# A change to a kernel

A Trainium2 kernel in raw Bass. Each change is traced through the code before it is run; then its result is given, and at the end why.

## The inputs

From the reference program:

~~~python
kernel_name = 'mk_xattn_ffn_d2_seqx_r8_8498e5'
~~~

The reference program's inputs, by name, type and shape:

~~~text
x: float32 [16, 128, 256]
ctx_1024: float32 [16, 128, 128]
fside_BxSx2_0: float32 [16, 128, 2]
mask_BxS2_bf1: bool [16, 128]
L0_xattn_Wq: float32 [256, 256]
L0_xattn_Wkv: float32 [128, 512]
L0_xattn_Wout: float32 [256, 256]
L0_xattn_bout: float32 [256]
L0_ffn_down_w: float32 [256, 128]
L0_ffn_down_b: float32 [128]
L0_ffn_up_w: float32 [128, 256]
L0_ffn_up_b: float32 [256]
L0_ffn_router_w: float32 [256, 8]
L0_ffn_router_b: float32 [8]
L0_ffn_shared_w1: float32 [128, 128]
L0_ffn_shared_b1: float32 [128]
L0_ffn_shared_w2: float32 [128, 128]
L0_ffn_shared_b2: float32 [128]
L0_ffn_core_w: float32 [256, 256]
L0_ffn_core_b: float32 [256]
L0_ffn_e0_w1: float32 [128, 128]
L0_ffn_e0_b1: float32 [128]
L0_ffn_e0_w2: float32 [128, 128]
L0_ffn_e0_b2: float32 [128]
L0_ffn_e1_w1: float32 [128, 256]
L0_ffn_e1_b1: float32 [256]
L0_ffn_e1_w2: float32 [256, 128]
L0_ffn_e1_b2: float32 [128]
L0_ffn_e2_w1: float32 [128, 384]
L0_ffn_e2_b1: float32 [384]
L0_ffn_e2_w2: float32 [384, 128]
L0_ffn_e2_b2: float32 [128]
L0_ffn_e3_w1: float32 [128, 512]
L0_ffn_e3_b1: float32 [512]
L0_ffn_e3_w2: float32 [512, 128]
L0_ffn_e3_b2: float32 [128]
L0_ffn_e4_w1: float32 [128, 128]
L0_ffn_e4_b1: float32 [128]
L0_ffn_e4_w2: float32 [128, 128]
L0_ffn_e4_b2: float32 [128]
L0_ffn_e5_w1: float32 [128, 256]
L0_ffn_e5_b1: float32 [256]
L0_ffn_e5_w2: float32 [256, 128]
L0_ffn_e5_b2: float32 [128]
L0_ffn_e6_w1: float32 [128, 384]
L0_ffn_e6_b1: float32 [384]
L0_ffn_e6_w2: float32 [384, 128]
L0_ffn_e6_b2: float32 [128]
L0_ffn_e7_w1: float32 [128, 512]
L0_ffn_e7_b1: float32 [512]
L0_ffn_e7_w2: float32 [512, 128]
L0_ffn_e7_b2: float32 [128]
L1_xattn_Wq: float32 [256, 2048]
L1_xattn_Wk: float32 [128, 1024]
L1_xattn_Wv: float32 [128, 1024]
L1_xattn_Wo: float32 [2048, 256]
L1_ffn_w_gating: float32 [2, 256, 1024]
L1_ffn_w_linear: float32 [1024, 256]
~~~

## The kernel

This version passes the check below. Parts that the changes do not touch are left out, as marked.

~~~python
from contextlib import ExitStack
import numpy as np
import concourse.bass as bass
from concourse import mybir
ALU = mybir.AluOpType
ACT = mybir.ActivationFunctionType
AX_X = mybir.AxisListType.X
F32 = mybir.dt.float32
F32R = mybir.dt.float32r
BF16 = mybir.dt.bfloat16
FP16 = mybir.dt.float16
FP8 = mybir.dt.float8e4
# ... lines 13 to 15 left out
P = 128
BATCHES = 16
GB = 4
GROUPS = BATCHES // GB
GT = GB * P
D = 256
# ... lines 22 to 25 left out
H0, HD0 = 32, 8
SLOT = 64
STACK = 48
MAXROW = 48
QSTACK = MAXROW + 3
HT4 = 4
NE = 4
VW = HD0 + 1
# ... lines 34 to 40 left out
NHT = len(HT)
# ... lines 42 to 51 left out
def program(nc, a, out):
    keep, front = ExitStack(), ExitStack()
    def sb(name, shape, dt, to=keep):
        return to.enter_context(nc.sbuf_tensor(name, shape, dt))
# ... lines 56 to 59 left out
    for name, n_cols in (("down", DK * P), ("core", DK * D), ("up", D), ("w1", (NHT + 1) * P), ("w2", (NHT + 1) * P),
                         ("qk", H1 * DK * P)):
# ... lines 62 to 74 left out
    t.before = sb("before", [P, EXPERTS, EXPERTS], F32)
# ... lines 76 to 90 left out
    t.cos = sb("cos", [P, BATCHES, 4], F32, front)
    t.sin = sb("sin", [P, BATCHES, 4], F32, front)
    t.stack = sb("stack", [P, 2 * H0, SLOT], BF16, front)
    t.values = [sb(f"values{i}", [P, H0, 3, VW], BF16, front) for i in range(2)]
# ... lines 95 to 111 left out
class Signals:
    def __init__(self, nc, tag):
        self.nc, self.tag, self.all = nc, tag, []
        self.stack = ExitStack()
    def __call__(self, name):
        s = self.stack.enter_context(self.nc.semaphore(f"{self.tag}_{name}"))
        self.all.append(s)
        return s
    def clear(self):
# ... lines 121 to 123 left out
        self.stack.close()
def bc(ap, shape):
    return ap.to_broadcast(shape)
# ... lines 127 to 132 left out
def ln_root(dve, t, s_ln):
    n = 2 * GB
    dve.wait_ge(s_ln, n)
    dve.tensor_scalar(t.var[:], t.moments[:, :, 1], EPS, None, ALU.add).then_inc(s_ln, 1)
# ... lines 137 to 142 left out
    dve.tensor_scalar(t.rstd[:].bitcast(I32), t.ln_a[:].bitcast(I32), -1.0, float(0x5F3759DF),
                      ALU.mult, ALU.add).then_inc(s_ln, 1)
    dve.tensor_scalar(t.var[:], t.var[:], -0.5, None, ALU.mult).then_inc(s_ln, 1)
    n += 2
    for _ in range(3):
        dve.wait_ge(s_ln, n)
        dve.tensor_tensor(t.ln_a[:], t.rstd[:], t.rstd[:], ALU.mult).then_inc(s_ln, 1)
        dve.wait_ge(s_ln, n + 1)
        dve.tensor_tensor(t.ln_b[:], t.ln_a[:], t.var[:], ALU.mult).then_inc(s_ln, 1)
        dve.wait_ge(s_ln, n + 2)
        dve.scalar_tensor_tensor(t.rstd[:], t.ln_b[:], 1.5, t.rstd[:], ALU.add, ALU.mult).then_inc(s_ln, 1)
        n += 3
def ln_scale(dve, t, x, s_ln):
    dve.wait_ge(s_ln, LN_READY[0] - 1)
    for b in range(GB):
        dve.tensor_scalar(t.ln[:, b, :], x[:, b, :], t.moments[:, b, 0:1], t.rstd[:, b:b + 1],
                          ALU.subtract, ALU.mult).then_inc(s_ln, 1)
# ... lines 160 to 164 left out
class Banks:
    def __init__(self, t, sem, names, banks=range(8)):
# ... lines 167 to 181 left out
    def wait_filled(self, eng, name):
        b, n = self.place[name]
        eng.wait_ge(self.filled[b], n + 1)
    def empty(self, last, name):
        last.then_inc(self.emptied[self.place[name][0]], 1)
    def wait_emptied(self, eng, name):
        b, n = self.place[name]
        eng.wait_ge(self.emptied[b], n + 1)
# ... lines 190 to 193 left out
def cols(parts, start, n):
    return [p[:, start:start + n] for p in parts]
class RingBanks:
# ... lines 197 to 208 left out
    fill, wait_filled, empty, wait_emptied = Banks.fill, Banks.wait_filled, Banks.empty, Banks.wait_emptied
def rope_attention(nc, a, t, out):
    work = ExitStack()
    def sb(name, shape, dt):
        return work.enter_context(nc.sbuf_tensor("ra_" + name, shape, dt))
# ... lines 214 to 216 left out
    w.cos, w.sin = sb("cos", [P, GB, 4], F32), sb("sin", [P, GB, 4], F32)
    w.xt = [[sb(f"xt_{n}{i}", [P, 3 * P], F32R) for n in ("hi", "lo")] for i in range(2)]
    w.qkv = [sb(f"qkv{i}", [P, 3 * D], F32) for i in range(2)]
    w.rot = sb("rot", [P, 2 * H0, 4, 2], F32)
    w.by_cos, w.by_sin = sb("by_cos", [P, 2 * H0, 4, 2], F32), sb("by_sin", [P, 2 * H0, 4, 2], F32)
    w.rest = w.by_cos[:].rearrange("p h a j -> p (h a j)")
    w.vrest = w.by_sin[:, 0:H0].rearrange("p h a j -> p h (a j)")
    w.part = [sb(f"part{n}", [P, 2 * H0, HD0], BF16) for n in (1, 2, 3)]
    w.k_t = [sb(f"k_t{i}", [P, H0 // 2, P], BF16) for i in range(2)]
    w.q_t = [sb(f"q_t{i}", [P, H0 // 2, P], BF16) for i in range(2)]
    w.top, w.top_rest = sb("top", [P, H0], F32), sb("top_rest", [P, H0], F32)
    w.probs = [sb(f"probs{i}", [P, BANK], F32) for i in range(NE)]
    w.probs_hi = [sb(f"probs_hi{i}", [P, BANK], FP16) for i in range(NE)]
    w.probs_lo = [sb(f"probs_lo{i}", [P, BANK], FP16) for i in range(NE)]
    w.mixed = sb("mixed", [P, H0, VW], F32)
    w.inv = sb("inv", [P, H0], F32)
# ... lines 233 to 240 left out
def rope_steps(nc, a, t, w, out, first):
    sem = Signals(nc, "ra")
    filling, draining = isinstance(first, int) and first == 0, isinstance(first, int) and first == BATCHES
    P_, R_, T_, E_, O_ = range(5)
    TILES = H0 // HT4
    def on(s, stage):
        return (not filling or s >= stage) and (not draining or s < stage)
    def nth(s, stage):
        return sum(on(i, stage) for i in range(s))
    def here(s, stage):
        return s >= 0 and on(s, stage)
    ps = RingBanks(t, sem, range(6))
    mix_bank = t.bank[6:8]
    any_p = on(0, P_)
    s_x = sem("x_and_context_loaded")
    s_tab = sem("rope_tables_copied")
    s_ln = sem("ln_steps")
    s_res = [sem("even_x_loaded"), sem("odd_x_loaded")]
    s_store = [sem("even_x_stored"), sem("odd_x_stored")]
    s_bias = sem("bout_added")
    s_xhi = sem("xt_hi_ready")
    s_rope, s_split, s_vsplit = sem("rope_steps"), sem("split_steps"), sem("value_split_steps")
# ... lines 263 to 283 stand in the diff
            def stacked(name, s, half, src):
                ps.claim(pe, (name, s, half))
                o = ps[(name, s, half)][:].bitcast(BF16).rearrange("p (u k) -> p u k", k=P)
                for u in range(8):
                    h = src + 2 * (8 * half + u)
                    last = pe.transpose(o[:, u, :], t.stack[:, h:h + 2, :].rearrange("p h r -> p (h r)"), t.ident16[:])
                ps.fill(last, (name, s, half))
# ... lines 291 to 297 stand in the diff
                if i == 0 and here(s - 2, R_):
                    pe.wait_ge(s_vsplit, 4 * nth(s - 2, R_) + 4)
                v = t.values[(s + 1) % 2][:].rearrange("p h n d -> p h (n d)")
                for j, h in enumerate(heads(i)):
                    o = mix_bank[half][:, (h % 16) * 3 * VW:(h % 16 + 1) * 3 * VW]
                    pe.matmul(o, w.probs_hi[n % NE][:, j * P:(j + 1) * P], v[:, h, :],
                              start=(i % 4 == 0 and j == 0), stop=False, skip_group_check=True)
                    last = pe.matmul(o[:, 0:2 * VW], w.probs_lo[n % NE][:, j * P:(j + 1) * P], v[:, h, 0:2 * VW],
                                     start=False, stop=True, skip_group_check=True)
                last.then_inc(s_mix, 1)
            def scores(name, s, i, q_t, k_t, rows):
                ps.claim(pe, (name, s, i))
                for j, h in enumerate(heads(i)):
                    r, u = SLOT * (h % 2), h // 2
                    k, q = k_t[r:r + rows, u, :], q_t[r:r + rows, u, :]
                    last = pe.matmul(ps[(name, s, i)][:, j * P:(j + 1) * P], k if name == "score" else q,
                                     q if name == "score" else k, start=True, stop=True)
                ps.fill(last, (name, s, i))
            def top(s, i):
                if on(s, T_):
                    if i == 0 and here(s - 1, R_):
                        ps.wait_emptied(pe, ("qT", s - 1, 1))
                        ps.wait_emptied(pe, ("qT", s - 1, 0))
                        ps.wait_emptied(pe, ("kT", s - 1, 0))
                        ps.wait_emptied(pe, ("kT", s - 1, 1))
                    scores("top", s, i, w.q_t[s % 2], w.k_t[s % 2], STACK)
            def score(s, i):
                if on(s, E_):
                    if i == 0 and here(s - 1, T_):
                        ps.wait_emptied(pe, ("qmT", s - 1, 0))
                        ps.wait_emptied(pe, ("qmT", s - 1, 1))
                    scores("score", s, i, w.q_t[(s + 1) % 2], w.k_t[(s + 1) % 2], QSTACK)
            def project_x(s):
                pe.wait_ge(s_ln, LN_READY[s])
                pe.wait_ge(s_x, 32)
                ps.claim(pe, ("xt", s))
                o = ps[("xt", s)]
                for k in range(DK):
                    pe.transpose(o[:, k * P:(k + 1) * P], t.ln[:, s, k * P:(k + 1) * P], t.ident[:])
                ps.fill(pe.transpose(o[:, 2 * P:3 * P], t.ctx[:, s, :], t.ident[:]), ("xt", s))
            def project_qkv(s):
                ps.wait_emptied(pe, ("xt", s))
                ps.claim(pe, ("q", s))
                for k in range(DK):
                    last = split_matmul(pe, ps[("q", s)][:, 0:D], cols(w.xt[s % 2], k * P, P),
                                        cols((t.hi["wq"], t.lo["wq"]), k * D, D), k == 0, k == DK - 1)
                ps.fill(last, ("q", s))
                ps.claim(pe, ("kv", s))
# ... lines 346 to 393 stand in the diff
                n = nth(s, O_)
                if n >= 2:
                    sp.wait_ge(s_store[n % 2], 16 * (n // 2))
                sp.dma_start(w.res[n % 2][:], a["x"][bass.ds(first + s - O_, 1)].rearrange("b p d -> (b p) d")).then_inc(s_res[n % 2], 16)
            if any_p:
                rows = bass.ds(first, GB)
                sp.dma_start(t.x[:], a["x"][rows].rearrange("b p d -> p b d")).then_inc(s_x, 16)
                sp.dma_start(t.ctx[:], a["ctx_1024"][rows].rearrange("b p d -> p b d")).then_inc(s_x, 16)
            steps = [s for s in range(GB) if on(s, O_)]
            for s in steps[0:1]:
                load_res(s)
            for s in steps:
                n = nth(s, O_)
                if s + 1 in steps:
                    load_res(s + 1)
                ps.wait_emptied(sp, ("out", s))
                sp.dma_start(out[bass.ds(first + s - O_, 1)].rearrange("b p d -> (b p) d"), w.res[n % 2][:]).then_inc(s_store[n % 2], 16)
            for par in range(2):
                if len(steps) > par:
                    sp.wait_ge(s_store[par], 16 * ((len(steps) - par + 1) // 2))
        @block.scalar
        def _(act):
            def evacuate(s, names):
                for name, to in names:
                    for half in range(2):
                        ps.wait_filled(act, (name, s, half))
                        ps.empty(act.activation(to[:, 8 * half:8 * half + 8, :].rearrange("p u k -> p (u k)"),
                                                ps[(name, s, half)][:].bitcast(BF16), ACT.Copy), (name, s, half))
            def exponentials(s, i):
# ... lines 423 to 429 stand in the diff
                ps.empty(act.activation(w.probs_hi[n % NE][:], ps[("score", s, i)][:], ACT.Exp,
                                        scale=HD0 ** -0.5), ("score", s, i))
            def xt_hi(s):
                ps.wait_filled(act, ("xt", s))
                act.activation(w.xt[s % 2][0][:], ps[("xt", s)][:, 0:3 * P], ACT.Copy).then_inc(s_xhi, 1)
            def qkv_out(s):
                ps.wait_filled(act, ("q", s))
                if here(s - 1, R_):
                    act.wait_ge(s_rope, 4 * nth(s - 1, R_) + 4)
                    act.wait_ge(s_vsplit, 4 * nth(s - 1, R_) + 4)
                ps.empty(act.activation(w.qkv[s % 2][:, 0:D], ps[("q", s)][:, 0:D], ACT.Copy), ("q", s))
                ps.wait_filled(act, ("kv", s))
                ps.empty(act.activation(w.qkv[s % 2][:, D:3 * D], ps[("kv", s)][:], ACT.Copy), ("kv", s))
            for s in range(GB):
                for i in range(TILES):
                    if on(s, E_):
                        exponentials(s, i)
                    if on(s, O_) and i == 1:
                        ps.wait_filled(act, ("at", s))
# ... lines 449 to 468 stand in the diff
            if r_steps:
                n, tables = len(r_steps), bass.ds(first + r_steps[0] - R_, len(r_steps))
                pool.tensor_copy(w.cos[:, 0:n, :], t.cos[:, tables, :]).then_inc(s_tab, 1)
                pool.tensor_copy(w.sin[:, 0:n, :], t.sin[:, tables, :]).then_inc(s_tab, 1)
# ... lines 473 to 500 stand in the diff
                        pool.wait_ge(s_stack, 7 * n)
# ... lines 502 to 522 stand in the diff
                    pool.wait_ge(s_vsplit, 4 * n + 3)
                    pool.tensor_tensor(parts[:, :, 2, 0:HD0], w.vrest, parts[:, :, 1, 0:HD0], ALU.subtract).then_inc(s_vsplit, 1)
            if r_steps:
                pool.wait_ge(s_vsplit, 4 * len(r_steps))
        @block.vector
        def _(dve):
            def xt_lo(s):
                dve.wait_ge(s_xhi, nth(s, P_) + 1)
                ps.empty(dve.tensor_tensor(w.xt[s % 2][1][:], ps[("xt", s)][:, 0:3 * P],
                                           w.xt[s % 2][0][:].bitcast(F32), ALU.subtract), ("xt", s))
            def restack(s, copies):
                q = t.stack[:, 0:H0, 0:STACK].rearrange("p h (n d) -> p h n d", d=HD0)
                k = t.stack[:, H0:2 * H0, 0:STACK].rearrange("p h (n d) -> p h n d", d=HD0)
                for of_q, n, at_, step, of in copies:
                    to, src = (q, w.part[of][:, 0:H0, :]) if of_q else (k, w.part[of][:, H0:2 * H0, :])
                    dve.tensor_copy(to[:, :, at_:at_ + step * (n - 1) + 1:step, :],
                                    src.unsqueeze(2).to_broadcast([P, H0, n, HD0])).then_inc(s_stack, 1)
            for s in range(GB):
                m, o = nth(s, T_), nth(s, O_)
                if on(s, O_):
                    if here(s - 1, O_):
                        ps.wait_filled(dve, ("at", s - 1))
                    for half in range(2):
                        if here(s - 1, E_):
                            dve.wait_ge(s_mix, TILES * nth(s - 1, E_) + TILES // 2 * (half + 1))
                        if o:
                            dve.wait_ge(s_att, 2 * o)
                        dve.tensor_reduce(w.mixed[:, 16 * half:16 * half + 16, :],
                                          mix_bank[half][:, 0:16 * 3 * VW].rearrange("p (h n d) -> p h d n", n=3, d=VW),
                                          AX_X, ALU.add).then_inc(s_sum, 1)
                    dve.wait_ge(s_sum, 2 * o + 2)
                    dve.reciprocal(w.inv[:], w.mixed[:, :, HD0]).then_inc(s_att, 1)
                    dve.wait_ge(s_att, 2 * o + 1)
                    dve.tensor_tensor(w.att[:].rearrange("p (h d) -> p h d", d=HD0), w.mixed[:, :, 0:HD0],
                                      w.inv[:].unsqueeze(2).to_broadcast([P, H0, HD0]), ALU.mult).then_inc(s_att, 1)
# ... lines 558 to 605 stand in the diff
class Routing:
    def __init__(self, nc, t, sem, ps, group):
        self.t, self.ps = t, ps
        self.work = ExitStack()
        def sb(name, shape, dt):
            return self.work.enter_context(nc.sbuf_tensor(tag("ro_", group) + name, shape, dt))
        E = EXPERTS
        self.xf = sb("xf", [P, DK, GT], F32)
        self.gx = self.xf[:].rearrange("p k n -> p (k n)")
        self.xt = [sb(f"xt_{n}", [P, DK * GT], F32R) for n in ("hi", "lo")]
# ... lines 616 to 648 left out
    def split_x(self, dve):
        for k in range(DK):
# ... lines 651 to 654 left out
            self.ps.empty(dve.tensor_tensor(self.xt[1][:, part], self.ps[("next_xt", k)][:], self.xt[0][:, part].bitcast(F32),
                                            ALU.subtract), ("next_xt", k))
    def multiply(self, pe):
        E, ps, t = EXPERTS, self.ps, self.t
# ... lines 659 to 671 left out
    def gelus(self, act):
        t, ps = self.t, self.ps
        ps.wait_filled(act, ("h",))
        ps.empty(act.activation(self.gh[:], ps[("h",)][:], ACT.Gelu, bias=t.bias_cols[:, BIAS_DOWN:BIAS_DOWN + 1]), ("h",))
# ... lines 676 to 679 left out
    def split_gelu_h(self, dve):
# ... lines 681 to 683 left out
        dve.tensor_tensor(self.t.gelu_h[1][:], self.gh[:], self.t.gelu_h[0][:].bitcast(F32), ALU.subtract).then_inc(self.s_ghp, 1)
    def split_gelu_x(self, dve):
# ... lines 686 to 688 left out
        dve.tensor_tensor(self.t.gelu_x[1][:], self.gx, self.t.gelu_x[0][:].bitcast(F32), ALU.subtract).then_inc(self.s_gxp, 1)
# ... lines 690 to 693 left out
    def over_e(self, m):
        return m[:].unsqueeze(2).to_broadcast([P, GB, EXPERTS])
    def gates_1(self, dve):
        E, ps, logit = EXPERTS, self.ps, self.logit
        ps.wait_filled(dve, ("router",))
        ps.empty(dve.tensor_tensor(logit[:], ps[("router",)][:, 0:GB * E].rearrange("p (b e) -> p b e", e=E),
                                   self.t.router_bias[:].unsqueeze(1).to_broadcast([P, GB, E]), ALU.add), ("router",))
        ps.wait_emptied(dve, ("router",))
        self.step(dve, dve.reduce_max(self.mx[:], logit[:], AX_X))
        self.step(dve, dve.tensor_tensor(logit[:], logit[:], self.over_e(self.mx), ALU.subtract))
# ... lines 704 to 706 left out
    def gates_2(self, dve):
        E, step, gate, logit = EXPERTS, self.step, self.gate, self.logit
        dve.wait_ge(self.s_exp, 1)
        step(dve, dve.reduce_sum(self.tot[:], self.weight[:], AX_X))
        step(dve, dve.reciprocal(self.tot[:], self.tot[:]))
        step(dve, dve.tensor_tensor(gate[:], self.weight[:], self.over_e(self.tot), ALU.mult))
        step(dve, dve.reduce_max(self.mx[:], gate[:], AX_X))
        step(dve, dve.tensor_tensor(logit[:], gate[:], self.over_e(self.mx), ALU.subtract))
        mine = gate[:].unsqueeze(3).to_broadcast([P, GB, E, E])
        other = gate[:].unsqueeze(2).to_broadcast([P, GB, E, E])
        step(dve, dve.tensor_tensor(self.above[:], other, mine, ALU.is_gt))
        step(dve, dve.tensor_tensor(self.ties[:], other, mine, ALU.is_equal))
        step(dve, dve.tensor_tensor(self.ties[:], self.ties[:], self.t.before[:].unsqueeze(1).to_broadcast([P, GB, E, E]), ALU.mult))
        step(dve, dve.tensor_tensor(self.above[:], self.above[:], self.ties[:], ALU.add))
        step(dve, dve.reduce_sum(self.rank[:], self.above[:], AX_X))
# ... lines 722 to 724 left out
    def gates_3(self, dve):
# ... lines 726 to 728 left out
        step(dve, dve.scalar_tensor_tensor(weight, rank, float(TOP_K), weight, ALU.is_lt, ALU.mult))
        step(dve, dve.reduce_sum(self.tot[:], self.weight[:], AX_X))
        step(dve, dve.reciprocal(self.tot[:], self.tot[:]))
        step(dve, dve.tensor_tensor(self.gate[:], self.weight[:], self.over_e(self.tot), ALU.mult))
# ... lines 733 to 742 left out
    def gates_lo(self, dve):
        dve.wait_ge(self.s_ghi, 1)
        self.ps.empty(dve.tensor_tensor(self.t.gates_t[1][:], self.ps[("gates",)][0:EXPERTS, :], self.t.gates_t[0][:].bitcast(F32),
                                        ALU.subtract), ("gates",))
def route_first(nc, a, t, out):
    sem = Signals(nc, "rf")
    ps = RingBanks(t, sem, range(8))
# ... lines 750 to 780 left out
def experts(nc, a, t, group):
    work = ExitStack()
    def sb(name, shape, dt):
        return work.enter_context(nc.sbuf_tensor(tag("ex_", group) + name, shape, dt))
    sem = Signals(nc, "ex")
# ... lines 786 to 791 left out
    TILES = NHT + 1
# ... lines 793 to 795 left out
    names = [("hid", n) for n in range(TILES)] + [("fin", b) for b in range(GB)]
    ps = Banks(t, sem, names, range(5))
# ... lines 798 to 800 left out
    s_gated, s_hi, s_lo = sem("gated_ready"), sem("gated_hi_ready"), sem("gated_lo_ready")
    s_mul, s_spread = sem("second_products"), sem("gates_spread")
    s_acc = sem("sum_parts")
    with nc.Block(no_gpsimd_drain=True) as block:
# ... lines 805 to 809 left out
        def _(act):
            for n in range(TILES + 1):
                if n < TILES:
# ... lines 813 to 815 left out
                    ps.empty(act.activation(hid[n % NA][:], ps[("hid", n)][:], ACT.Gelu,
# ... lines 817 to 823 left out
            act.wait_ge(s_mul, TILES)
            act.activation(acc[0][:], sum_bank[:], ACT.Identity, bias=t.moe_const[:, 0:1]).then_inc(s_acc, 1)
        @block.gpsimd
        def _(pool):
            for b in range(GB):
                pool.tensor_tensor(t.x[:, b, :], t.x_next[:, b, :], t.ffn_bias[:], ALU.add).then_inc(s_bias, 1)
            for n in range(TILES):
# ... lines 831 to 833 left out
                pool.tensor_tensor(gat[n % NG][1][:], gated[n % NG][:], gat[n % NG][0][:].bitcast(F32),
                                   ALU.subtract).then_inc(s_lo, 1)
        @block.vector
        def _(dve):
            for n in range(TILES):
                ps.wait_emptied(dve, ("hid", n))
                if n >= NG:
                    dve.wait_ge(s_lo, n - NG + 1)
                if n == SHARED:
                    dve.tensor_scalar(gated[n % NG][:], hid[n % NA][:], 0.1, None, ALU.mult).then_inc(s_gated, 1)
# ... lines 844 to 847 left out
                dve.scalar_tensor_tensor(gated[n % NG][:], hid[n % NA][:], t.idle[:, n:n + 1], gate_bank[e % 2][:],
                                         ALU.subtract, ALU.mult).then_inc(s_gated, 1)
            dve.wait_ge(s_acc, 1)
            dve.scalar_tensor_tensor(acc[1][:], sum_bank[:], t.moe_const[:, 0:1], acc[0][:].bitcast(F32),
                                     ALU.add, ALU.subtract).then_inc(s_acc, 1)
            for b in range(GB):
                ps.wait_filled(dve, ("fin", b))
                dve.wait_ge(s_bias, b + 1)
                ps.empty(dve.tensor_tensor(t.x[:, b, :], ps[("fin", b)][:, 0:D], t.x[:, b, :], ALU.add), ("fin", b))
        @block.tensor
        def _(pe):
            for n in range(TILES + AHEAD):
                if n < TILES:
                    if n in first_of:
# ... lines 862 to 864 left out
                        pick = t.pick[:, e:e + 1].to_broadcast([E, P])
# ... lines 866 to 870 left out
                if n >= AHEAD:
                    m = n - AHEAD
                    pe.wait_ge(s_lo, m + 1)
                    split_matmul(pe, sum_bank[:], cols((t.hi["w2"], t.lo["w2"]), m * P, P),
                                 [g[:] for g in gat[m % NG]], m == 0, m == TILES - 1).then_inc(s_mul, 1)
# ... lines 876 to 886 left out
def vision_attention(nc, a, t, group, out, route_next):
    work = ExitStack()
    def sb(name, shape, dt):
        return work.enter_context(nc.sbuf_tensor(tag("va_", group) + name, shape, dt))
    sem = Signals(nc, "va")
# ... lines 892 to 901 left out
    top, den = sb("top", [P, H1, GB], F32), sb("den", [P, H1, GB], F32)
    LAG = 5
    Q_, S_, T_, Z_, O_ = 0, 1, 3, 4, 5
    ps = RingBanks(t, sem, range(6))
# ... lines 906 to 913 left out
    with nc.Block(no_gpsimd_drain=True) as block:
        @block.tensor
        def _(pe):
# ... lines 917 to 928 left out
            for s in range(H1 + LAG):
                if s - Q_ < H1:
                    h = s - Q_
                    ps.claim(pe, ("q", h))
                    for k in range(DK):
                        last = split_matmul(pe, ps[("q", h)][:], cols((t.hi["qk"], t.lo["qk"]), (h * DK + k) * P, P),
# ... lines 935 to 984 left out
        def _(act):
# ... lines 986 to 990 left out
            for s in range(H1 + LAG):
# ... lines 992 to 997 left out
                if 0 <= s - S_ < H1:
# ... lines 999 to 1002 left out
                    for b in range(GB):
                        act.activation(pr[h % NP][:, b, :], sm[h % NS][:, b, :], ACT.Exp, scale=SCALE,
                                       bias=top[:, h, b:b + 1], accum_out=den[:, h, b:b + 1]).then_inc(s_exp, 1)
# ... lines 1006 to 1023 left out
        def _(pool):
            for h in range(H1):
                pool.wait_ge(s_den, 2 * h + 2)
                p = pr[h % NP]
                pool.tensor_tensor(p[:], p[:], den[:, h, :].unsqueeze(2).to_broadcast([P, GB, P]), ALU.mult).then_inc(s_norm, 1)
        @block.vector
        def _(dve):
# ... lines 1031 to 1036 left out
            dve.tensor_scalar(bias[:], mask[:], BIG, -BIG, ALU.mult, ALU.add).then_inc(s_mb, 1)
            dve.wait_ge(s_mb, 1)
            for s in range(H1 + LAG):
                if 0 <= s - S_ < H1:
# ... lines 1041 to 1047 left out
                    dve.reduce_max(top[:, h, :], sm[h % NS][:], AX_X).then_inc(s_top, 1)
                    dve.wait_ge(s_top, 2 * h + 1)
                    dve.tensor_scalar(top[:, h, :], top[:, h, :], -BIG / 10, -SCALE, ALU.max, ALU.mult).then_inc(s_top, 1)
# ... lines 1051 to 1085 left out
            for b in range(GB):
                dve.wait_ge(s_out, H1)
                dve.tensor_tensor(t.x[:, b, :], out_bank[b // 2][:, b % 2 * D:(b % 2 + 1) * D], t.x[:, b, :], ALU.add).then_inc(s_res, 1)
# ... lines 1089 to 1092 left out
def gated_ffn(nc, a, t, group, out):
    work = ExitStack()
    def sb(name, shape, dt):
        return work.enter_context(nc.sbuf_tensor(tag("gf_", group) + name, shape, dt))
    sem = Signals(nc, "gf")
    x8 = sb("x8", [P, DK, GT], FP8)
    xq = sb("xq", [P, DK, GT], BF16)
    N = 3
# ... lines 1101 to 1115 left out
    ps = Banks(t, sem, names)
# ... lines 1117 to 1122 left out
    with nc.Block(no_gpsimd_drain=True) as block:
# ... lines 1124 to 1155 left out
        def _(pool):
            def mask(i):
# ... lines 1158 to 1160 left out
                pool.tensor_tensor(is_big[i % N][:], prod[i % N][:], below[i % N][:], ALU.subtract).then_inc(s_mask, 1)
            for j in range(FT):
# ... lines 1163 to 1168 left out
                pool.tensor_tensor(prod[j % N][:], gelu[j % N][:], up[j % N][:], ALU.mult).then_inc(s_prod, 1)
# ... lines 1170 to 1173 left out
        def _(dve):
# ... lines 1175 to 1197 left out
            for b in range(GB):
                ps.wait_emptied(dve, ("out", b))
                dve.tensor_tensor(t.x[:, b, :], res[:, b, :], t.x[:, b, :], ALU.add).then_inc(s_res, 1)
# ... lines 1201 to 1225 left out
def e4m3_parts(dve, x, below, big, s):
    limit = 247.0 if x.dtype == BF16 else float(np.nextafter(np.float32(248), np.float32(0)))
    dve.tensor_scalar(below, x, limit, -limit, ALU.min, ALU.max).then_inc(s, 1)
    dve.tensor_scalar(big, x, ROUND * 32, ROUND * 32, ALU.add, ALU.subtract).then_inc(s, 1)
# ... lines 1230 to 1241 left out
def prepare(nc, a, t):
    work = ExitStack()
    def sb(name, shape, dt):
        return work.enter_context(nc.sbuf_tensor("pr_" + name, shape, dt))
    sem = Signals(nc, "pr")
    STAGE = 4
# ... lines 1248 to 1253 left out
    s_hi, s_lo = sem("hi_parts"), sem("lo_parts")
# ... lines 1255 to 1257 left out
    with nc.Block(no_gpsimd_drain=True) as block:
        @block.sync
        def _(sp):
            sp.dma_start(pos[:], a["fside_BxSx2_0"].rearrange("b p c -> p b c")).then_inc(s_pos, 16)
            sp.dma_start(t.bout[:], a["L0_xattn_bout"].rearrange("(a n) -> a n", a=1).to_broadcast([P, D])).then_inc(s_row, 16)
            for n, (_, _, name, k) in enumerate(chunks):
                if n >= STAGE:
                    sp.wait_ge(s_lo, n - STAGE + 1)
                w = a[name]
                cols_ = w.shape[1] * k
                to = stage[n % STAGE][:].rearrange("p k n -> p (k n)")[:, 0:cols_].rearrange("p (k n) -> p k n", k=k)
                sp.dma_start(to, w.rearrange("(k p) n -> p k n", p=P)).then_inc(s_stage[n % STAGE], 16)
            sp.wait_ge(s_row, 16)
        @block.scalar
        def _(act):
# ... lines 1273 to 1278 left out
            act.activation(t.cos[:], angle[:], ACT.Sin).then_inc(s_sin, 1)
            act.activation(t.sin[:], turns[:], ACT.Sin).then_inc(s_sin, 1)
        @block.vector
        def _(dve):
# ... lines 1283 to 1300 left out
            for n, (to, col, name, k) in enumerate(chunks):
                n_cols = a[name].shape[1] * k
                dve.wait_ge(s_hi, n + 1)
                dve.tensor_tensor(t.lo[to][:, col:col + n_cols], stage[n % STAGE][:].rearrange("p k n -> p (k n)")[:, 0:n_cols],
                                  t.hi[to][:, col:col + n_cols].bitcast(F32), ALU.subtract).then_inc(s_lo, 1)
        @block.gpsimd
        def _(pool):
            pool.memset(t.ident[:], 0.0).then_inc(s_const, 1)
            pool.memset(t.ident16[:], 0.0).then_inc(s_const, 1)
            pool.memset(t.stack[:], 0.0).then_inc(s_const, 1)
# ... lines 1311 to 1316 left out
            pool.memset(t.stack[:, H0:2 * H0, MAXROW:QSTACK], 1.0).then_inc(s_const, 1)
            for v in t.values:
                pool.memset(v[:, :, 0, HD0:VW], 1.0).then_inc(s_const, 1)
# ... lines 1320 to 1326 left out
def prepare_experts(nc, a, t, sem, work):
# ... lines 1328 to 1330 left out
    row = 0
# ... lines 1332 to 1343 left out
    def load(sp):
        for to, src in loads:
            sp.dma_start(to, src).then_inc(s_rows, 16)
        sp.dma_start(t.router[:].rearrange("p (k e) -> p k e", k=DK),
                     a["L0_ffn_router_w"].rearrange("(k p) e -> p k e", p=P)).then_inc(s_rest, 16)
        sp.dma_start(t.router_bias[:], as_row("L0_ffn_router_b").to_broadcast([P, EXPERTS])).then_inc(s_rest, 16)
        sp.dma_start(t.ffn_bias[:], as_row("L0_ffn_up_b").to_broadcast([P, D])).then_inc(s_core, 16)
        sp.dma_start(core_b[:], as_row("L0_ffn_core_b").to_broadcast([P, D])).then_inc(s_core, 16)
    def multiply(pe):
        pe.wait_ge(s_rows, 16 * len(loads))
        pe.transpose(t.bank[6][:, 0:row], rows[0:row, :], t.ident[0:row, 0:row]).then_inc(s_turned, 1)
# ... lines 1355 to 1361 left out
    def activate(act):
        act.wait_ge(s_turned, 1)
        act.activation(t.bias_cols[:, 0:row], t.bank[6][:, 0:row], ACT.Copy).then_inc(s_cols, 1)
        act.wait_ge(s_cols, 1)
        act.activation(t.idle[:], t.bias_cols[:, 0:NHT], ACT.Gelu).then_inc(s_idle, 1)
    def vector(dve):
        dve.wait_ge(s_cols, 1)
        dve.reduce_sum(t.moe_const[:], t.bias_cols[:, NHT + 1:NHT + 1 + EXPERTS], AX_X).then_inc(s_sum, 1)
        dve.wait_ge(s_sum, 1)
        shared = NHT + 1 + EXPERTS
        dve.scalar_tensor_tensor(t.moe_const[:], t.bias_cols[:, shared:shared + 1], 0.1, t.moe_const[:],
                                 ALU.mult, ALU.add).then_inc(s_sum, 1)
        dve.wait_ge(s_sum, 2)
        dve.wait_ge(s_prod, 1)
        dve.tensor_tensor(t.moe_const[:], t.moe_const[:], t.bank[7][:, 0:1], ALU.add).then_inc(s_sum, 1)
        dve.wait_ge(s_rest, 32)
        for e in range(EXPERTS):
            dve.tensor_scalar(t.router_bias[:, e:e + 1], t.router_bias[:, e:e + 1], -float(np.float32(COST[e])), None,
                              ALU.add).then_inc(s_add, 1)
        dve.wait_ge(s_core, 32)
        dve.tensor_tensor(t.ffn_bias[:], t.ffn_bias[:], core_b[:], ALU.add).then_inc(s_add, 1)
# ... lines 1383 to 1390 left out
def prepare_vision(nc, a, t, sem, work):
    def sb(name, shape, dt):
        return work.enter_context(nc.sbuf_tensor("pv_" + name, shape, dt))
# ... lines 1394 to 1404 left out
    ps = Banks(t, sem, names, range(6))
# ... lines 1406 to 1441 left out
    def activate(act):
        for name, to in (("k", wk_t), ("v", wv_t)):
# ... lines 1444 to 1446 left out
        for g in range(KV1):
            part = slice(g * REP * DK * P, (g + 1) * REP * DK * P)
            ps.wait_filled(act, ("qk", g))
            act.activation(t.hi["qk"][:, part], ps[("qk", g)][:], ACT.Copy).then_inc(s_hi, 1)
# ... lines 1451 to 1453 left out
    def vector(dve):
        for g in range(KV1 + 1):
            if g < KV1:
                ps.wait_filled(dve, ("q", g))
                if g >= 2:
                    ps.wait_filled(dve, ("qk", g - 2))
# ... lines 1460 to 1463 left out
                ps.empty(dve.tensor_tensor(t.lo["qk"][:, part], ps[("qk", g - 1)][:], t.hi["qk"][:, part].bitcast(F32),
                                           ALU.subtract), ("qk", g - 1))
    return Parts(load, activate, vector, multiply)
def prepare_gated(nc, a, t, sem, work):
    N = GATED_BUFFERS
    raw = [work.enter_context(nc.sbuf_tensor(f"pg_raw{i}", [P, F], F32)) for i in range(N)]
# ... lines 1470 to 1480 left out
    s_parts, s_small, s_mask, s_round = sem("parts"), sem("small"), sem("masks"), sem("rounding_steps")
    def load(sp, start, stop):
        for n in range(start, min(stop, len(jobs))):
# ... lines 1484 to 1486 left out
            to = raw[n % N][:] if per_ is None else raw[n % N][:].rearrange("p (j n) -> p j n", j=per_)
            sp.dma_start(to, src).then_inc(s_raw[n % N], 16)
# ... lines 1489 to 1509 left out
    def pool(pool):
        for n in range(len(jobs)):
# ... lines 1512 to 1514 left out
            pool.tensor_tensor(is_big[n % N][:], raw[n % N][:], below[n % N][:], ALU.subtract).then_inc(s_mask, 1)
    return Parts(load, activate, vector, pool=pool)
def prepare_rest(nc, a, t):
    sem = Signals(nc, "pr2")
# ... lines 1519 to 1572 left out
~~~

## The check

Each version is built for the chip and then run in the instruction-level simulator with its race detector on. The run must end, and the outputs must be finite and agree with the reference within bounds. A version can fail by a data race, a semaphore race, a deadlock, NaN or inf, wrong values, a read of memory that it has not written, or a refusal by the build. The simulator fills memory that was never written with NaN and refuses most reads of bytes that still belong to an earlier tile.

## Change 1, to the kernel above

~~~diff
--- before.py
+++ after.py
@@ -263,21 +263,28 @@
     s_stack = sem("stack_writes")
     s_neg = sem("negative_top_steps")
     s_exp = sem("probs_ready")
-    s_lo = [sem("even_probs_lo_ready"), sem("odd_probs_lo_ready")]
+    s_lo_dve, s_lo_pool = sem("dve_probs_lo_ready"), sem("pool_probs_lo_ready")
     s_mix, s_sum = sem("score_tiles_mixed"), sem("mixes_summed")
     s_att = sem("attention_steps")
     s_ahi = sem("at_hi_ready")
+    TOPS = {1: (0, 1), 2: (2, 3), 3: (4, 5), 4: (6, 7)}
+    POOL_LOW = (1, 7)
+    AT_OUT, PROJECT_X, PROJECT_QKV, QM_TURN, K_TURN, Q_TURN = 1, 1, 3, 5, 5, 6
     def heads(i):
         return [2 * (HT4 * (i // 2) + j) + i % 2 for j in range(HT4)]
     def of_heads(m, i):
         return m[:].rearrange("p (u j r) -> p u j r", j=HT4, r=2)[:, i // 2, :, i % 2]
+    def low_done(n):
+        steps, i = divmod(n, TILES)
+        pools = len(POOL_LOW) * steps + sum(p < i for p in POOL_LOW)
+        return (s_lo_pool, pools + 1) if i in POOL_LOW else (s_lo_dve, n - pools + 1)
     def probs_low(eng, s, i):
         n = TILES * nth(s, E_) + i
         ps.wait_emptied(eng, ("score", s, i))
         if n >= NE:
             eng.wait_ge(s_mix, n - NE + 1)
         eng.tensor_tensor(w.probs_lo[n % NE][:], w.probs[n % NE][:], w.probs_hi[n % NE][:],
-                          ALU.subtract).then_inc(s_lo[n % 2], 1)
+                          ALU.subtract).then_inc(low_done(n)[0], 1)
     with nc.Block(no_gpsimd_drain=True) as block:
         @block.tensor
         def _(pe):
@@ -291,7 +298,7 @@
             def mix(s, i):
                 n = TILES * nth(s, E_) + i
                 ps.wait_emptied(pe, ("score", s, i))
-                pe.wait_ge(s_lo[n % 2], n // 2 + 1)
+                pe.wait_ge(*low_done(n))
                 half = i // 4
                 if i % 4 == 0 and nth(s, E_) and on(s, O_):
                     pe.wait_ge(s_sum, 2 * nth(s, O_) + half + 1)
@@ -346,48 +353,47 @@
                 ps.fill(split_matmul(pe, ps[("kv", s)][:], cols(w.xt[s % 2], 2 * P, P),
                                      cols((t.hi["wkv"], t.lo["wkv"]), 0, 2 * D), True, True), ("kv", s))
             for s in range(GB):
-                for i in range(2):
-                    top(s, i)
-                    score(s, i)
+                score(s, 0)
+                score(s, 1)
                 if on(s, O_):
                     pe.wait_ge(s_att, 2 * nth(s, O_) + 2)
                     ps.claim(pe, ("at", s))
                     for k in range(DK):
                         last = pe.transpose(ps[("at", s)][:, k * P:(k + 1) * P], w.att[:, k * P:(k + 1) * P], t.ident[:])
                     ps.fill(last, ("at", s))
-                if on(s, P_) and s:
-                    project_x(s)
                 for i in range(TILES):
                     if i + 2 < TILES:
-                        top(s, i + 2)
                         score(s, i + 2)
+                    for n in TOPS.get(i, ()):
+                        top(s, n)
                     if on(s, E_):
                         mix(s, i)
-                    if on(s, O_) and i == 1:
+                    if on(s, P_) and s and i == PROJECT_X:
+                        project_x(s)
+                    if on(s, O_) and i == AT_OUT:
                         ps.wait_emptied(pe, ("at", s))
                         ps.claim(pe, ("out", s))
                         for k in range(DK):
                             last = split_matmul(pe, ps[("out", s)][:, 0:D], cols(w.at, k * P, P),
                                                 cols((t.hi["wout"], t.lo["wout"]), k * D, D), k == 0, k == DK - 1)
                         ps.fill(last, ("out", s))
-                    if on(s, P_) and s and i == 3:
+                    if on(s, P_) and s and i == PROJECT_QKV:
                         project_qkv(s)
-                if on(s, T_):
-                    pe.wait_ge(s_neg, 4 * nth(s, T_) + 4)
-                    stacked("qmT", s, 0, 0)
-                    stacked("qmT", s, 1, 0)
+                    if on(s, T_) and i == QM_TURN:
+                        pe.wait_ge(s_neg, 4 * nth(s, T_) + 4)
+                        stacked("qmT", s, 0, 0)
+                        stacked("qmT", s, 1, 0)
+                    if on(s, R_) and i == K_TURN:
+                        pe.wait_ge(s_stack, 7 * nth(s, R_) + 4)
+                        stacked("kT", s, 0, H0)
+                        stacked("kT", s, 1, H0)
+                    if on(s, R_) and i == Q_TURN:
+                        pe.wait_ge(s_stack, 7 * nth(s, R_) + 7)
+                        stacked("qT", s, 0, 0)
+                        stacked("qT", s, 1, 0)
                 if on(s, P_) and not s:
                     project_x(s)
-                if on(s, R_):
-                    pe.wait_ge(s_stack, 7 * nth(s, R_) + 4)
-                    stacked("kT", s, 0, H0)
-                    stacked("kT", s, 1, H0)
-                if on(s, P_) and not s:
                     project_qkv(s)
-                if on(s, R_):
-                    pe.wait_ge(s_stack, 7 * nth(s, R_) + 7)
-                    stacked("qT", s, 0, 0)
-                    stacked("qT", s, 1, 0)
         @block.sync
         def _(sp):
             def load_res(s):
@@ -423,7 +429,7 @@
                 n = TILES * nth(s, E_) + i
                 ps.wait_filled(act, ("score", s, i))
                 if n >= NE:
-                    act.wait_ge(s_lo[n % 2], (n - NE) // 2 + 1)
+                    act.wait_ge(*low_done(n - NE))
                 act.activation(w.probs[n % NE][:], ps[("score", s, i)][:], ACT.Exp, scale=HD0 ** -0.5).then_inc(s_exp, 1)
                 if n >= NE:
                     act.wait_ge(s_mix, n - NE + 1)
@@ -449,20 +455,19 @@
                         if here(s - 1, O_):
                             ps.wait_filled(act, ("out", s - 1))
                         act.activation(w.at[0][:], ps[("at", s)][:, 0:D], ACT.Copy).then_inc(s_ahi, 1)
-                    if on(s, P_) and s and i == 1:
+                    if on(s, P_) and s and i == PROJECT_X:
                         xt_hi(s)
-                    if on(s, P_) and s and i == 5:
+                    if on(s, P_) and s and i == PROJECT_QKV + 1:
                         qkv_out(s)
-                if on(s, T_):
-                    evacuate(s, [("qmT", w.q_t[s % 2])])
+                    if on(s, T_) and i == QM_TURN + 1:
+                        evacuate(s, [("qmT", w.q_t[s % 2])])
+                    if on(s, R_) and i == K_TURN + 1:
+                        evacuate(s, [("kT", w.k_t[(s + 1) % 2])])
+                    if on(s, R_) and i == Q_TURN + 1:
+                        evacuate(s, [("qT", w.q_t[(s + 1) % 2])])
                 if on(s, P_) and not s:
                     xt_hi(s)
-                if on(s, R_):
-                    evacuate(s, [("kT", w.k_t[(s + 1) % 2])])
-                if on(s, P_) and not s:
                     qkv_out(s)
-                if on(s, R_):
-                    evacuate(s, [("qT", w.q_t[(s + 1) % 2])])
         @block.gpsimd
         def _(pool):
             r_steps = [s for s in range(GB) if on(s, R_)]
@@ -473,28 +478,28 @@
                 pool.wait_ge(s_tab, 2)
             flat = [x[:].rearrange("p h d -> p (h d)") for x in w.part]
             whole = w.rot[:].rearrange("p h a j -> p (h a j)")
+            def rotate(s):
+                n = nth(s, R_)
+                if here(s - 1, P_):
+                    ps.wait_emptied(pool, ("kv", s - 1))
+                    ps.wait_emptied(pool, ("q", s - 1))
+                if n:
+                    pool.wait_ge(s_split, 4 * n)
+                if n > 1:
+                    pool.wait_ge(s_vsplit, 4 * (n - 1))
+                qk = w.qkv[(s + 1) % 2][:, 0:2 * D].rearrange("p (h a j) -> p h a j", a=4, j=2)
+                for to, table in ((w.by_cos, w.cos), (w.by_sin, w.sin)):
+                    pool.tensor_tensor(to[:], qk, table[:, n, :].unsqueeze(1).unsqueeze(3).to_broadcast([P, 2 * H0, 4, 2]),
+                                       ALU.mult).then_inc(s_rope, 1)
+                pool.wait_ge(s_rope, 4 * n + 2)
+                pool.tensor_tensor(w.rot[:, :, :, 0], w.by_cos[:, :, :, 0], w.by_sin[:, :, :, 1], ALU.subtract).then_inc(s_rope, 1)
+                pool.tensor_tensor(w.rot[:, :, :, 1], w.by_sin[:, :, :, 0], w.by_cos[:, :, :, 1], ALU.add).then_inc(s_rope, 1)
             for s in range(GB):
                 n = nth(s, R_)
-                qkv = w.qkv[(s + 1) % 2]
-                if on(s, R_):
-                    if here(s - 1, P_):
-                        ps.wait_emptied(pool, ("kv", s - 1))
-                        ps.wait_emptied(pool, ("q", s - 1))
-                    if n:
-                        pool.wait_ge(s_split, 4 * n)
-                        pool.wait_ge(s_vsplit, 4 * n)
-                    qk = qkv[:, 0:2 * D].rearrange("p (h a j) -> p h a j", a=4, j=2)
-                    for to, table in ((w.by_cos, w.cos), (w.by_sin, w.sin)):
-                        pool.tensor_tensor(to[:], qk, table[:, n, :].unsqueeze(1).unsqueeze(3).to_broadcast([P, 2 * H0, 4, 2]),
-                                           ALU.mult).then_inc(s_rope, 1)
+                if on(s, R_) and n == 0:
+                    rotate(s)
                 if on(s, E_):
-                    probs_low(pool, s, 1)
-                if on(s, R_):
-                    pool.wait_ge(s_rope, 4 * n + 2)
-                    pool.tensor_tensor(w.rot[:, :, :, 0], w.by_cos[:, :, :, 0], w.by_sin[:, :, :, 1], ALU.subtract).then_inc(s_rope, 1)
-                    pool.tensor_tensor(w.rot[:, :, :, 1], w.by_sin[:, :, :, 0], w.by_cos[:, :, :, 1], ALU.add).then_inc(s_rope, 1)
-                if on(s, E_):
-                    probs_low(pool, s, 3)
+                    probs_low(pool, s, POOL_LOW[0])
                 if on(s, R_):
                     pool.wait_ge(s_rope, 4 * n + 4)
                     if n:
@@ -502,21 +507,24 @@
                     pool.tensor_scalar(flat[0], whole, 1.0, 0.0, ALU.mult, ALU.add).then_inc(s_split, 1)
                     pool.wait_ge(s_split, 4 * n + 1)
                     pool.tensor_tensor(w.rest, whole, flat[0], ALU.subtract).then_inc(s_split, 1)
-                if on(s, E_):
-                    probs_low(pool, s, 5)
-                if on(s, R_):
                     pool.wait_ge(s_split, 4 * n + 2)
                     pool.tensor_scalar(flat[1], w.rest, 1.0, 0.0, ALU.mult, ALU.add).then_inc(s_split, 1)
                     pool.wait_ge(s_split, 4 * n + 3)
                     pool.tensor_tensor(flat[2], w.rest, flat[1], ALU.subtract).then_inc(s_split, 1)
                 if on(s, E_):
-                    probs_low(pool, s, 7)
+                    for i in POOL_LOW[1:]:
+                        probs_low(pool, s, i)
+                if s + 1 < GB and on(s + 1, R_) and nth(s + 1, R_):
+                    rotate(s + 1)
                 if on(s, R_):
-                    v, parts = qkv[:, 2 * D:3 * D].rearrange("p (h d) -> p h d", d=HD0), t.values[(s + 1) % 2]
+                    v = w.qkv[(s + 1) % 2][:, 2 * D:3 * D].rearrange("p (h d) -> p h d", d=HD0)
+                    parts = t.values[(s + 1) % 2]
                     if on(s, E_):
                         pool.wait_ge(s_mix, TILES * (nth(s, E_) + 1))
                     pool.tensor_scalar(parts[:, :, 0, 0:HD0], v, 1.0, 0.0, ALU.mult, ALU.add).then_inc(s_vsplit, 1)
                     pool.wait_ge(s_vsplit, 4 * n + 1)
+                    if s + 1 < GB and on(s + 1, R_) and nth(s + 1, R_):
+                        pool.wait_ge(s_rope, 4 * (n + 1) + 4)
                     pool.tensor_tensor(w.vrest, v, parts[:, :, 0, 0:HD0], ALU.subtract).then_inc(s_vsplit, 1)
                     pool.wait_ge(s_vsplit, 4 * n + 2)
                     pool.tensor_scalar(parts[:, :, 1, 0:HD0], w.vrest, 1.0, 0.0, ALU.mult, ALU.add).then_inc(s_vsplit, 1)
@@ -558,48 +566,48 @@
                 if on(s, T_) and m:
                     dve.wait_ge(s_neg, 4 * m)
                 for i in range(TILES):
+                    if on(s, E_) and i not in POOL_LOW:
+                        probs_low(dve, s, i)
                     if on(s, T_):
-                        ps.wait_filled(dve, ("top", s, i))
-                        ps.empty(dve.reduce_max(of_heads(w.top, i), ps[("top", s, i)][:].rearrange("p (j k) -> p j k", k=P),
-                                                AX_X), ("top", s, i))
-                    if on(s, E_) and i % 2 == 0:
-                        probs_low(dve, s, i)
-                    if on(s, O_) and i == 2:
+                        for n in TOPS.get(i, ()):
+                            ps.wait_filled(dve, ("top", s, n))
+                            ps.empty(dve.reduce_max(of_heads(w.top, n), ps[("top", s, n)][:].rearrange("p (j k) -> p j k", k=P),
+                                                    AX_X), ("top", s, n))
+                    if on(s, O_) and i == 1:
                         dve.wait_ge(s_ahi, o + 1)
                         ps.empty(dve.tensor_tensor(w.at[1][:], ps[("at", s)][:, 0:D], w.at[0][:].bitcast(F32), ALU.subtract), ("at", s))
-                    if on(s, P_) and s and i == 3:
+                    if on(s, P_) and s and i == 2:
                         xt_lo(s)
-                    if on(s, O_) and i == 4:
+                    if on(s, O_) and i == AT_OUT + 1:
                         ps.wait_filled(dve, ("out", s))
                         dve.wait_ge(s_res[o % 2], 16 * (o // 2 + 1))
                         dve.tensor_tensor(w.res[o % 2][:], w.res[o % 2][:], t.bout[:], ALU.add).then_inc(s_bias, 1)
                         dve.wait_ge(s_bias, o + 1)
                         ps.empty(dve.tensor_tensor(w.res[o % 2][:], ps[("out", s)][:, 0:D], w.res[o % 2][:], ALU.add), ("out", s))
-                if on(s, T_):
-                    for i in range(TILES):
-                        ps.wait_emptied(dve, ("top", s, i))
-                    row = [t.stack[:, 0:H0, MAXROW + n] for n in range(3)]
-                    dve.tensor_scalar(row[0], w.top[:], -1.0, None, ALU.mult).then_inc(s_neg, 1)
-                    dve.wait_ge(s_neg, 4 * m + 1)
-                    dve.scalar_tensor_tensor(w.top_rest[:], w.top[:], -1.0, row[0], ALU.mult, ALU.subtract).then_inc(s_neg, 1)
-                    dve.wait_ge(s_neg, 4 * m + 2)
-                    dve.tensor_copy(row[1], w.top_rest[:]).then_inc(s_neg, 1)
-                    dve.wait_ge(s_neg, 4 * m + 3)
-                    dve.tensor_tensor(row[2], w.top_rest[:], row[1], ALU.subtract).then_inc(s_neg, 1)
+                    if on(s, T_) and i == QM_TURN - 1:
+                        for n in range(TILES):
+                            ps.wait_emptied(dve, ("top", s, n))
+                        row = [t.stack[:, 0:H0, MAXROW + n] for n in range(3)]
+                        dve.tensor_scalar(row[0], w.top[:], -1.0, None, ALU.mult).then_inc(s_neg, 1)
+                        dve.wait_ge(s_neg, 4 * m + 1)
+                        dve.scalar_tensor_tensor(w.top_rest[:], w.top[:], -1.0, row[0], ALU.mult, ALU.subtract).then_inc(s_neg, 1)
+                        dve.wait_ge(s_neg, 4 * m + 2)
+                        dve.tensor_copy(row[1], w.top_rest[:]).then_inc(s_neg, 1)
+                        dve.wait_ge(s_neg, 4 * m + 3)
+                        dve.tensor_tensor(row[2], w.top_rest[:], row[1], ALU.subtract).then_inc(s_neg, 1)
+                    if on(s, R_) and i == K_TURN - 1:
+                        dve.wait_ge(s_split, 4 * nth(s, R_) + 4)
+                        if here(s - 1, R_):
+                            ps.wait_filled(dve, ("qT", s - 1, 1))
+                        restack(s, ((False, 2, 0, 3, 0), (False, 1, 5, 1, 0), (False, 2, 1, 3, 1), (False, 1, 2, 1, 2)))
+                    if on(s, R_) and i == Q_TURN - 1:
+                        if on(s, T_):
+                            ps.wait_filled(dve, ("qmT", s, 1))
+                        restack(s, ((True, 3, 0, 1, 0), (True, 2, 3, 1, 1), (True, 1, 5, 1, 2)))
                 if on(s, P_) and not s:
                     dve.wait_ge(s_x, 32)
                     layer_norm(dve, t, s_ln)
-                if on(s, R_):
-                    dve.wait_ge(s_split, 4 * nth(s, R_) + 4)
-                    if here(s - 1, R_):
-                        ps.wait_filled(dve, ("qT", s - 1, 1))
-                    restack(s, ((False, 2, 0, 3, 0), (False, 1, 5, 1, 0), (False, 2, 1, 3, 1), (False, 1, 2, 1, 2)))
-                if on(s, P_) and not s:
                     xt_lo(s)
-                if on(s, R_):
-                    if on(s, T_):
-                        ps.wait_filled(dve, ("qmT", s, 1))
-                    restack(s, ((True, 3, 0, 1, 0), (True, 2, 3, 1, 1), (True, 1, 5, 1, 2)))
     sem.clear()
 def tag(prefix, group):
     return prefix if not isinstance(group, int) else f"{prefix}{group}_"
~~~

### Trace

1. Hunks in the diff's order.
 - Setup: `s_lo` becomes `s_lo_dve`/`s_lo_pool`; `TOPS`, `POOL_LOW`, turn constants and `low_done` are added.
 - PE `mix`: waits on `low_done(n)`.
 - PE loop: new order of scores, tops, `project_x`, `out`, q/kv and the `qmT`/`kT`/`qT` turns, over the six ring banks.
 - ACT: `exponentials` waits on `low_done(n - NE)`; the evacuations move to i=6 and i=7.
 - Pool: `rotate(s + 1)` is pulled into step s; lows are 1 and 7 only; waits on `s_vsplit` and `s_rope` change.
 - DVE: takes lows 0,2,3,4,5,6; tops come in pairs; negative-top rows and both restacks move to i=4 and i=5.

2. Does `low_done` count correctly? TILES = 32/4 = 8. n=0 gives (dve, 1); n=1 (pool, 1); n=2 has pools=1, so (dve, 2); n=6 (dve, 6); n=7 (pool, 2). n=8: pools=2, 8-2+1=7, and step 0 gave DVE six increments. n=9: (pool, 3). Each semaphore has one incrementing engine, and `probs_low` uses `low_done(n)[0]`. The counts agree.

3. Probs buffers, NE=4. `exponentials` waits for low n-4 before overwriting `probs` and `s_mix >= n - NE + 1` before `probs_hi`; `probs_low` has the same `s_mix` wait before `probs_lo`. For n=11 (step 1, i=3) the low awaited is n=7, giving (pool, 2). Pool issues low 7 before `rotate` and the value split. No overwrite is open.

4. Steady PE claims with s>0: score0, score1, at, score2, score3, top0, top1, xt, out, score4, top2, top3, score5, top4, top5, q, kv, score6, top6, top7, score7, qm0, qm1, k0, k1, q0, q1. The claim body is left out; taking ring reuse six claims later, can any claim wait on something PE issues afterwards?
 - top1 needs score0 emptied and xt needs score1: ACT's exp 0 and 1, whose mixes belong to the previous step.
 - out needs at: ACT and DVE at i=1; DVE's preceding top0 and top1 are already issued.
 - top4 needs xt and top5 needs out: DVE does both at i=2, after low 2 and tops 2,3. PE issued xt and out at i=1.
 - q needs score4: ACT's exp 4 precedes `qkv_out` at i=4.
 - top6 needs score5: exp 5 follows `qkv_out(s)`, whose q and kv PE filled at i=3; exp 5 also needs Pool's low 1 and mix 1, both earlier.
 - qm0 and qm1 need q and kv, emptied by `qkv_out`. k0 needs score6: exp 6 precedes the evacuations at i=6. q1 needs score7: exp 7 precedes the qT evacuation at i=7.
 No claim points forward.

5. Remaining cross waits at the turns. PE's mix5 needs DVE's low 5, which follows the negative rows and the K restack at i=4. The K restack waits `s_split` 4n+4; Pool reaches it after low 1, needing only `s_rope` 4n+4 and `s_stack` 7n. The Q restack at DVE i=5 waits for `("qmT", s, 1)`; PE fills that after mix5, and low 5 is already done by then. mix6 needs low 6 at DVE i=6, after that restack; PE has already issued qmT. mix7 needs Pool's low 7, which needs exp 7, which needs low 3 and mix 3. The graph closes without a loop.

6. Edge steps.
 - Filling s=1 runs P and R: xt, q, kv, k0, k1, q0, q1; `rotate(1)` runs with n=0 and waits for kv(0), which PE makes at the end of s=0.
 - Filling s=2 adds tops: q reuses top1, kv reuses xt, emptied by DVE at i=2.
 - Draining s=0 has no P: out reuses score1, score4 reuses at, top5 reuses out; all are emptied earlier.
 - Draining s=2 has E and O: score4, score5, score6, score7 reuse score0, score1, at, score2. These advance.

7. Is `rotate(s + 1)` early enough to cause a cycle? It waits kv(s) and q(s), emptied by ACT at i=4, or after the loop when s=0. At s=0 those need DVE's `layer_norm` and `xt_lo`, neither of which waits on the rotation. `qkv_out(s)` waits for value split s-1, which follows `rotate(s)`, and that needs kv(s-1) and q(s-1), beside Pool's own earlier splits. No circle.

8. Do the aliases break? `w.rest` is `by_cos`, `w.vrest` is in `by_sin`. `rotate(s+1)`, with n'=n+1, waits `s_split >= 4*(n+1)`, so all reads of `w.rest` and `rot` by step s are complete. It waits `s_vsplit >= 4*n` for n'>1, so value splits through s-1 are complete; split s has not begun. For n'=1 no earlier value split exists. Split s then writes `w.vrest` only after `s_rope >= 4*(n+1)+4`, all four operations of the new rotation. The reduced constant is matched by that added wait. The last step has no rotation and already waited 4n+4. These are explicit waits, as the Trainium skill's GPSIMD page demands between dependent Pool instructions.

9. QKV slots. `rotate(s+1)` reads `w.qkv[(s+2) % 2]`, the slot `qkv_out(s)` wrote. `qkv_out(s)` overwrites the slot last read by rotation and value split s-1, after `s_rope` and `s_vsplit` at 4*nth(s-1)+4. The value split into `t.values[(s + 1) % 2]` keeps its `s_mix` wait for all eight mixes. Closed.

10. Does moving the turns early overwrite `q_t` or `k_t`? qmT(s) goes to `q_t[s%2]`, read by tops(s), all issued by i=4. kT(s) and qT(s) go to index (s+1)%2, read by scores(s); score7 is issued at i=5 before kT. ACT waits for the transposes' fills, and the Trainium skill's TensorE page says matmuls start and complete in program order. The next readers, top(s+1,0) and score(s+1,0), wait for the evacuations.

11. `t.stack`. Negative rows follow every top's emptying, hence qT(s-1). qmT(s) reads rows after `s_neg` 4m+4. The K restack waits qT(s-1,1); the Q restack waits qmT(s,1); kT and qT wait `s_stack` 7n+4 and 7n+7. `w.top` overwrite next step is held by `s_neg` 4*m. Ordered.

12. Mix banks: PE waits `s_att` before mix0, hence both reductions are done, including at s=0 where the `s_sum` wait is skipped. DVE reduces after the previous step's eight mixes. No same-bank overlap appears. Buffers and operand forms are unchanged, so space does not grow.

13. Weighing: no fault survived. The riskiest new access is `w.vrest` sharing `by_sin` with the early rotation, closed by `pool.wait_ge(s_rope, 4 * (n + 1) + 4)`. Residual doubt lies in the unseen claim body. The forecast is a pass.

Verdict before the run: it passes the check (chance of passing: 87 in 100).

### Result

The version passed the check.

## Why change 1 passed

A near version deadlocked:

~~~text
DeadlockException: Deadlock detected!
simulate(): machine quiescent with 25 timeline(s) still parked — deadlock:
  core 0 I-1035: parked on SemWait { wait: SyncWait { sync_type: semaphore, id: 112, ant_name: Some("ra_bank1_filled"), wait_mode: sem_ge_imm, wait_value: Some(8), wait_reg: None }, receive_overhead_ns: 7 }
  core 0 I-1079: parked on SemWait { wait: SyncWait { sync_type: semaphore, id: 97, ant_name: Some("barrier_Pool_Activation_PE_DVE_SP_release"), wait_mode: sem_ge_imm, wait_value: Some(1), wait_reg: None }, receive_overhead_ns: 0 }
[cut]
~~~

From that version to this one:

~~~diff
--- before.py
+++ after.py
@@ -270,5 +270,5 @@
     TOPS = {1: (0, 1), 2: (2, 3), 3: (4, 5), 4: (6, 7)}
     POOL_LOW = (1, 7)
-    AT_OUT, PROJECT_X, PROJECT_QKV, QM_TURN, K_TURN, Q_TURN = 1, 1, 3, 5, 4, 6
+    AT_OUT, PROJECT_X, PROJECT_QKV, QM_TURN, K_TURN, Q_TURN = 1, 1, 3, 5, 5, 6
     def heads(i):
         return [2 * (HT4 * (i // 2) + j) + i % 2 for j in range(HT4)]
@@ -460,9 +460,9 @@
                     if on(s, P_) and s and i == PROJECT_QKV + 1:
                         qkv_out(s)
-                    if on(s, T_) and i == QM_TURN:
+                    if on(s, T_) and i == QM_TURN + 1:
                         evacuate(s, [("qmT", w.q_t[s % 2])])
-                    if on(s, R_) and i == K_TURN:
+                    if on(s, R_) and i == K_TURN + 1:
                         evacuate(s, [("kT", w.k_t[(s + 1) % 2])])
-                    if on(s, R_) and i == Q_TURN:
+                    if on(s, R_) and i == Q_TURN + 1:
                         evacuate(s, [("qT", w.q_t[(s + 1) % 2])])
                 if on(s, P_) and not s:
~~~

The change passed. It could most easily have broken where ACT evacuates turned tiles while PE claims six ring banks in order. `i == K_TURN + 1` with `K_TURN` 5 puts the `kT` evacuation at i=6, after exponential 6. `k0` reuses `score6`'s bank, which exponential 6 empties. `qm0` and `qm1` reuse `q` and `kv`, emptied by `qkv_out` at i=4, and `q1` reuses `score7`, emptied before the `qT` evacuation at i=7.

In the near version `K_TURN` was 4 and ACT evacuated at `i == K_TURN`. In filling step s=3, ACT waits for `k0` at i=4, after exponential 4 and `qkv_out`. PE reaches `k0` only after claiming `top6`, six claims after `score5`. Exponential 5, which empties `score5`, stands behind that evacuation on ACT, so the cycle closes.

The message fits. Counting filling claims round-robin from 0, `top6` is claim 43: bank 1, eighth fill, matching `ra_bank1_filled` with value 8. The parked waiter is likely DVE's `ps.wait_filled(dve, ("top", s, n))`; the message names no engine, and the claim body is left out. Moving `K_TURN` alone was not run; by the code, the `kT` evacuation at i=5 would then wait on `k0`, which reuses `score6`'s bank, emptied only at i=6.

The deciding rule comes from the code: one ACT queue must empty a bank before waiting on a fill whose claim, or any claim before it, needs that bank.

On a chip. No chip run of this version is shown, and a pass in the simulator leaves that open.

The trace in hindsight. The forecast was right. Step 4 decided it: recounted, the steady step has 27 claims, and `k0` on `score6`, `q1` on `score7` and `top6` on `score5` are paired correctly, each emptied before the evacuation that could block it. Two sentences of the trace are too strong, though neither changes the verdict. Step 12 says that DVE reduces after the previous step's eight mixes, but by `TILES // 2 * (half + 1)` the first half waits only for the four mixes of its own bank. Step 8 overstates the GPSIMD page, which asks for a wait where a Pool instruction reads partitions that a different core wrote. Steps 4 and 6 rest on the left-out claim body, assumed to reuse a bank six claims later; the near version's bank 1 and value 8 agree with that count. Step 13 named `w.vrest` as the riskiest access, while the near version broke at the turns that steps 4 and 5 closed. The pass settles the doubt about the claim body for this simulator run only.

To carry over. When evacuations move among an engine's steps over a ring of banks, list the claims in order and check that the engine empties each reused bank before it waits for the fill that needs it or any fill after it.
